# A change to a kernel

A Trainium2 kernel in Tile for eight cores. Each change is traced through the code before it is run; then its result is given, and at the end why.

## The inputs

From the reference program:

~~~python
kernel_name = 'mk_vit_tower_d1_tok_img512_r4_bfeb8d'
~~~

The reference program's inputs, by name, type and shape, before any split over the cores:

~~~text
x: bfloat16 [64, 1, 128, 128]
L0_tok_W1_w: bfloat16 [128, 256]
L0_tok_W1_b: bfloat16 [128]
L0_tok_W1_sw: bfloat16 [128, 256]
L0_tok_W1_sb: bfloat16 [128]
L0_tok_W2_w: bfloat16 [128, 256]
L0_tok_W2_b: bfloat16 [128]
L0_tok_W2_sw: bfloat16 [128, 256]
L0_tok_W2_sb: bfloat16 [128]
L0_tok_W3_w: bfloat16 [128, 128]
L0_tok_W3_b: bfloat16 [128]
L0_tok_eps_in1: bfloat16 [256]
L0_tok_eps_out1: bfloat16 [128]
L0_tok_eps_in2: bfloat16 [256]
L0_tok_eps_out2: bfloat16 [128]
L0_attn_W_qkv: bfloat16 [128, 256]
L0_attn_W_proj: bfloat16 [128, 128]
L0_attn_b_proj: bfloat16 [128]
L0_ffn_expert_sel: bfloat16 [32, 128]
L0_ffn_keys: bfloat16 [32, 128, 128]
L0_ffn_values: bfloat16 [32, 128, 128]
~~~

## The kernel

This version passes the check below.

~~~python
import math
import numpy as np
import concourse.bass as bass
from concourse import mybir
BF = mybir.dt.bfloat16
F32 = mybir.dt.float32
AF = mybir.ActivationFunctionType
ALU = mybir.AluOpType
AX = mybir.AxisListType
TABLES = ("center", "mean", "pos_n", "pe_c", "ind_b", "swap", "live", "blk", "pos_p0", "pos_p1", "pe")
def input_shard_spec():
    return {"x": (("core_a", "core_b", "hbm"), None, None, None)}
def _constants():
    import ml_dtypes
    L, EMB = 64, 128
    pos = np.arange(L, dtype=np.float32)[:, None]
    div = np.exp(np.arange(0, EMB, 2, dtype=np.float32) * np.float32(-math.log(10000.0) / EMB))
    ang = (pos * div).astype(np.float32)
    pe = np.stack([np.sin(ang), np.cos(ang)], axis=-1).reshape(L, EMB).astype(np.float32)
    def halves(a):
        hi = a.astype(ml_dtypes.bfloat16).astype(np.float32)
        return np.concatenate([hi, a - hi], axis=0)
    k = np.arange(128)
    row, col = k[:, None], k[None, :]
    same = (row // 32) == (col // 32)
    t = {}
    t["center"] = np.eye(128) - 1.0 / 128
    t["mean"] = np.full((128, 128), 1.0 / 128)
    t["pos_n"] = (row % 64) == (col % 64)
    t["pos_p0"], t["pos_p1"] = ((row % 64) == ((2 * col + i) % 64) for i in range(2))
    t["pe"] = halves(pe)
    t["pe_c"] = halves(pe - pe.mean(axis=1, keepdims=True))
    live = same & (row % 32 < 16)
    t["live"] = live
    t["ind_b"] = (live & (col % 32 == 17)) | ((row == col) & (row % 32 == 16))
    t["swap"] = 2.0 * ((row == col) & (row % 32 < 16)) - 1.0 * (same & (row % 32 == 17) & (col % 32 == 16)) \
        - 1.0 * (same & (row % 32 == 16) & (col % 32 == 17))
    t["blk"] = (row // 64) == (col % 32 // 16)
    bf = np.concatenate([np.asarray(t[n], np.float32) for n in TABLES], axis=1)
    f32c = np.concatenate([(row % 32 == 16), np.broadcast_to(128.0 * np.arange(1, 33), (128, 32)),
                           128.0 * (row % 32 + 1)], axis=1).astype(np.float32)
    return f32c, bf.astype(ml_dtypes.bfloat16)
def kernel(tc, ins, outs):
    nc = tc.nc
    ins = {k: v[tuple(slice(None) for _ in v.shape)] for k, v in ins.items()}
    out = outs[0][tuple(slice(None) for _ in outs[0].shape)]
    f32c, bfc = _constants()
    f32_d = nc.inline_tensor(f32c, name="cf32")
    bf_d = nc.inline_tensor(bfc, name="cbf")
    NE, NS = 32, 12
    PSUM = bass.MemoryType.PSUM
    NoSync = mybir.DependencyInfo(mybir.DependencyClass.NoSync, mybir.DependencyReason.DATA)
    def after(later, earlier):
        tc.add_manual_dep(later.ins, earlier.ins.name, NoSync, reason="order")
    pe_last = []
    def mmul(**kw):
        pe_last[:] = [nc.tensor.matmul(**kw)]
        return pe_last[0]
    def transpose(**kw):
        pe_last[:] = [nc.tensor.transpose(**kw)]
        return pe_last[0]
    def warm(n, bank, rhs=None, cols=512):
        for _ in range(n):
            mm = nc.tensor.matmul(out=bank[:, 0:cols], lhsT=ones[:, 0:128], rhs=ones[:, 0:cols] if rhs is None else rhs, start=True, stop=True)
            if pe_last:
                after(mm, pe_last[0])
            pe_last[:] = [mm]
    with (
        tc.tile_pool(name="const", bufs=1) as cp,
        tc.tile_pool(name="act", bufs=1) as ap,
        tc.tile_pool(name="work", bufs=2) as wp,
    ):
        last = {}
        def load(eng, o, i):
            ins_ = eng.dma_start(out=o, in_=i)
            if id(eng) in last:
                after(ins_, last[id(eng)])
            last[id(eng)] = ins_
            return ins_
        SP, ACT, POOL = nc.sync, nc.scalar, nc.gpsimd
        cb = cp.tile([128, len(TABLES) * 128], BF, name="cb")
        T = {n: cb[:, i * 128:(i + 1) * 128] for i, n in enumerate(TABLES)}
        idt = cp.tile([128, 128], BF, name="idt")
        ident = idt[:]
        ones = cp.tile([128, 512], BF, name="ones")
        nc.vector.memset(ones[:], 1.0)
        nc.gpsimd.memset(ident, 0.0)
        xs = ap.tile([128, 8, 8, 16], BF, name="xs")
        eps = cp.tile([128, 6], BF, name="eps")
        bias = cp.tile([128, 6], BF, name="bias")
        brow = cp.tile([128, 128], BF, name="brow")
        wsb = cp.tile([128, 4, 256], BF, name="wsb")
        w3 = cp.tile([128, 128], BF, name="w3")
        wpn = cp.tile([128, 128], BF, name="wpn")
        wqkv = cp.tile([128, 256], BF, name="wqkv")
        sel = cp.tile([32, 128], BF, name="sel")
        cf = cp.tile([128, 34], F32, name="cf")
        keys = cp.tile([128, NE, 128], BF, name="keys")
        vals = cp.tile([128, NE, 128], BF, name="vals")
        load(SP, xs[:].rearrange("p a b c -> p (a b c)"), ins["x"].flatten().rearrange("(p f) -> p f", p=128))
        for i in range(2):
            load(SP, eps[:, 4 + i:5 + i], ins[f"L0_tok_eps_out{i + 1}"].unsqueeze(1))
            load(POOL, eps[:, 2 * i:2 * i + 2], ins[f"L0_tok_eps_in{i + 1}"].rearrange("(h p) -> p h", h=2))
        ident_ = nc.gpsimd.affine_select(out=ident, in_=ident, compare_op=ALU.not_equal, fill=1.0, base=0, pattern=[[-1, 128]],
                                         channel_multiplier=1)
        after(ident_, last[id(POOL)])
        last[id(POOL)] = ident_
        for j, n in enumerate(("L0_tok_W1_sw", "L0_tok_W2_sw", "L0_tok_W1_w", "L0_tok_W2_w")):
            load(SP, wsb[:, j, :], ins[n])
        for i, n in ((0, "L0_tok_W1_b"), (2, "L0_tok_W1_sb"), (4, "L0_tok_W3_b"), (5, "L0_attn_b_proj")):
            load(POOL, bias[:, i:i + 1], ins[n].unsqueeze(1))
        nc.gpsimd.memset(brow[:], 0.0)
        perm = cp.tile([128, 4, 2, 16], BF, name="perm")
        for g in range(2):
            nc.gpsimd.tensor_copy(out=perm[:, :, g, :], in_=ident[:, g * 64:(g + 1) * 64].rearrange("p (r d) -> p r d", r=4))
        load(SP, w3[:], ins["L0_tok_W3_w"])
        for i, n in ((1, "L0_tok_W2_b"), (3, "L0_tok_W2_sb")):
            load(SP, bias[:, i:i + 1], ins[n].unsqueeze(1))
        load(SP, cb[:, 0:512], bf_d[:, 0:512])
        load(SP, wqkv[:], ins["L0_attn_W_qkv"])
        load(SP, cf[:], f32_d[:, :])
        load(SP, wpn[:], ins["L0_attn_W_proj"])
        load(SP, sel[:], ins["L0_ffn_expert_sel"])
        load(SP, cb[:, 512:], bf_d[:, 512:])
        for i, n in enumerate(("L0_tok_W3_b", "L0_attn_b_proj")):
            load(POOL, brow[i:i + 1, :], ins[n].unsqueeze(0))
        for i in range(4):
            e = slice(8 * i, 8 * i + 8)
            load(SP, keys[:, e], ins["L0_ffn_keys"][e].rearrange("e d h -> d e h"))
        for i in range(4):
            e = slice(8 * i, 8 * i + 8)
            load(SP, vals[:, e], ins["L0_ffn_values"][e].rearrange("e h d -> h e d"))
        kf, vf = keys[:].rearrange("p e h -> p (e h)"), vals[:].rearrange("p e h -> p (e h)")
        col_b, code_row, code_col = cf[:, 0:1], cf[0:1, 1:33], cf[:, 33:34]
        nc.scalar.preload_act_table_set("sqrt_and_others")
        epsc = cp.tile([128, 2], F32, name="epsc")
        nc.vector.memset(epsc[:, 0:1], 1e-5)
        nc.vector.memset(epsc[:, 1:2], 1e-18)
        zT = ap.tile([128, 512], BF, name="zT")
        w3T = cp.tile([128, 128], BF, name="w3T")
        w3c = cp.tile([128, 128], BF, name="w3c")
        bc = cp.tile([128, 2], F32, name="bc")
        with tc.tile_pool(name="ps1", bufs=1, space=PSUM) as pp:
            psw = pp.tile([128, 2, 2, 128], BF, name="psw")
            pw = [pp.tile([128, 2, 128], BF, name=f"pw{i}") for i in range(2)]
            pgi = [[pp.tile([128, 256], F32, name="pgi00")], []]
            pts = [pp.tile([128, 4, 64, 2], BF, name=f"pxt{half}") for half in range(2)]
            pgi[0].append(pp.tile([128, 256], F32, name="pgi01"))
            bank = pp.tile([128, 512], F32, name="bank")
            warm(5, bank)
            ab = wp.tile([128, 6], F32, name="ab")
            sg = wp.tile([128, 6], F32, name="sg")
            fn = cp.tile([128, 6], F32, name="fn")
            xj = ap.tile([128, 8, 8, 16], BF, name="xj")
            xjs = [nc.vector.tensor_copy(out=xj[:, half * 4:half * 4 + 4],
                                         in_=xs[:, :, half * 4:half * 4 + 4, :].rearrange("p y j x -> p j y x")) for half in range(2)]
            def noise(c, prev=None):
                op_ = nc.vector.scalar_tensor_tensor(out=ab[:, c], in0=eps[:, c], scalar=-1.0, in1=eps[:, c], op0=ALU.mult, op1=ALU.max)
                if prev:
                    after(op_, prev)
                sg_ = nc.vector.tensor_scalar(out=sg[:, c], in0=eps[:, c], scalar1=0.0, scalar2=2.0, op0=ALU.is_ge, op1=ALU.mult)
                after(sg_, op_)
                root = nc.scalar.activation(out=ab[:, c], in_=ab[:, c], func=AF.Sqrt)
                f_ = nc.vector.scalar_tensor_tensor(out=fn[:, c], in0=sg[:, c], scalar=-1.0, in1=ab[:, c], op0=ALU.add, op1=ALU.mult)
                return root, sg_, f_
            _, sg_, _ = noise(slice(4, 6), xjs[0])
            after(xjs[1], sg_)
            swo = cp.tile([128, 2, 256], BF, name="swo")
            for i in range(2):
                prev = nc.vector.tensor_scalar(out=swo[:, i], in0=wsb[:, i], scalar1=fn[:, 4 + i:5 + i], scalar2=None, op0=ALU.mult)
            cps = []
            xT = ap.tile([128, 2, 64, 8], BF, name="xT")
            for half in range(2):
                pt = pts[half]
                for jj in range(4):
                    mmul(out=pt[:, jj].rearrange("p a b -> p (a b)"), lhsT=xj[:, half * 4 + jj].rearrange("p y x -> p (y x)"),
                         rhs=ident, is_transpose=True, start=True, stop=True)
                cps.append(nc.scalar.copy(
                    out=xT[:, :, :, half * 4:half * 4 + 4].rearrange("p h b j -> p j b h"), in_=pt[:]))
            for i in range(2):
                root, sg_, fin = noise(slice(2 * i, 2 * i + 2), prev)
                after(root, cps[i])
            tblm = nc.scalar.preload_act_table_set("mish")
            after(tblm, root)
            wT = cp.tile([128, 2, 2, 128], BF, name="wT")
            wn = cp.tile([128, 2, 2, 128], BF, name="wn")
            for i in range(2):
                for ph in range(2):
                    transpose(out=psw[:, i, ph, :], in_=swo[:, i, ph * 128:(ph + 1) * 128], identity=ident)
            for i in range(2):
                for ph in range(2):
                    transpose(out=pw[i][:, ph, :], in_=wsb[:, 2 + i, ph * 128:(ph + 1) * 128], identity=ident)
            warm(2, bank)
            bn = cp.tile([128, 2], F32, name="bn")
            prev = sg_
            for i in range(2):
                cp_ = nc.vector.tensor_copy(out=wT[:, i], in_=pw[i][:])
                after(cp_, prev)
                for ph in range(2):
                    wn_ = nc.vector.scalar_tensor_tensor(out=wn[:, i, ph], in0=psw[:, i, ph], scalar=fn[:, 2 * i + ph:2 * i + ph + 1],
                                                   in1=wT[:, i, ph], op0=ALU.mult, op1=ALU.add)
                prev = nc.vector.scalar_tensor_tensor(out=bn[:, i:i + 1], in0=bias[:, 2 + i:3 + i], scalar=fn[:, 4 + i:5 + i],
                                                      in1=bias[:, i:i + 1], op0=ALU.mult, op1=ALU.add)
                after(prev, wn_)
            mish = None
            pgi[1] = [pp.tile([128, 256], F32, name=f"pgi1{i}", tag=f"pxt{i}") for i in range(2)]
            p3 = pp.tile([128, 264], F32, name="p3", tag="pw1")
            for hf in range(2):
                cols = slice(hf * 256, hf * 256 + 256)
                for i in range(2):
                    for ph in range(2):
                        mmul(out=pgi[hf][i][:], lhsT=wn[:, i, ph, :], rhs=xT[:, ph, hf * 32:(hf + 1) * 32].rearrange("p b j -> p (b j)"),
                             start=(ph == 0), stop=(ph == 1))
                m = wp.tile([128, 256], F32, name="m")
                mish = nc.scalar.activation(out=m[:], in_=pgi[hf][0][:], func=AF.Mish, bias=bn[:, 0:1])
                z_ = nc.vector.scalar_tensor_tensor(out=zT[:, cols], in0=pgi[hf][1][:], scalar=bn[:, 1:2], in1=m[:], op0=ALU.add, op1=ALU.mult)
                if hf == 0:
                    mmul(out=p3[:, 128:256], lhsT=w3[:], rhs=T["center"], start=True, stop=True)
                    mmul(out=p3[:, 0:128], lhsT=w3[:], rhs=ident, start=True, stop=True)
                    mmul(out=p3[:, 256:258], lhsT=T["center"], rhs=bias[:, 4:6], start=True, stop=True)
                    after(nc.vector.tensor_copy(out=w3c[:], in_=p3[:, 128:256]), prev)
            nc.vector.tensor_copy(out=bc[:], in_=p3[:, 256:258])
            nc.vector.tensor_tensor(out=bc[:, 1:2], in0=bc[:, 0:1], in1=bc[:, 1:2], op=ALU.add)
            after(nc.vector.tensor_copy(out=w3T[:], in_=p3[:, 0:128]), z_)
            warm(3, bank)
        wq = cp.tile([128, 2, 4, 32], BF, name="wq")
        nc.gpsimd.memset(wq[:], 0.0)
        w4 = wqkv[:].rearrange("p (d c g r) -> p d c g r", d=16, c=2, g=2)
        for g in range(2):
            nc.gpsimd.tensor_copy(out=wq[:, g, :, 0:16].rearrange("p r d -> p d r"), in_=w4[:, :, 0, g, :])
        wv = cp.tile([128, 2, 4, 16], BF, name="wv")
        for g in range(2):
            nc.gpsimd.tensor_copy(out=wv[:, g].rearrange("p r d -> p d r"), in_=w4[:, :, 1, g, :])
        vbd = ap.tile([128, 8, 4, 2, 16], BF, name="vbd")
        nc.gpsimd.memset(vbd[:], 0.0)
        w = ap.tile([128, 4, NE], BF, name="w")
        tbl1 = nc.scalar.preload_act_table_set("natural_log_exp_and_others")
        after(tbl1, mish)
        yT = ap.tile([128, 512], BF, name="yT")
        xnT = ap.tile([128, 512], BF, name="xnT")
        atT = ap.tile([128, 512], BF, name="atT")
        wTm = ap.tile([128, 512], BF, name="wTm")
        pick = ap.tile([128, 2, NE], BF, name="pick")
        code = ap.tile([1, 2, 2, NE], BF, name="code")
        top = ap.tile([1, 2, NE], BF, name="top")
        ids = ap.tile([1, 2, NE], mybir.dt.int32, name="ids")
        count = ap.tile([1, 2], F32, name="count")
        every = [ap.tile([128, 8, 258 - 2 * i], BF, name=f"every{i}") for i in range(2)]
        mine = [ap.tile([128, 258 - 2 * i], BF, name=f"mine{i}") for i in range(2)]
        nc.gpsimd.memset(mine[0][:, 256:258], 0.0)
        wprT = cp.tile([128, 128], BF, name="wprT")
        wp2 = cp.tile([128, 2, 128], BF, name="wp2")
        wpc, wpr = wp2[:, 0], wp2[:, 1]
        selT = cp.tile([128, 32], BF, name="selT")
        ov = out.rearrange("b s d -> (b s) d").rearrange("(r h p t) d -> h p r (t d)", r=8, h=2, t=2)
        def layernorm(hc, bcol_, dst, tag):
            s = wp.tile([128, 256], BF, name=f"s{tag}")
            nc.scalar.activation(out=s[:], in_=hc[:, 0:256], func=AF.Square, bias=bcol_)
            mmul(out=hc[:, 256:512], lhsT=T["mean"], rhs=s[:], start=True, stop=True)
            rs = wp.tile([128, 256], F32, name=f"rs{tag}")
            ln = nc.scalar.activation(out=rs[:], in_=hc[:, 256:512], func=AF.Ln, bias=epsc[:, 0:1])
            after(ln, tbl1)
            nc.scalar.activation(out=rs[:], in_=rs[:], func=AF.Exp, scale=-0.5)
            nc.vector.scalar_tensor_tensor(out=dst, in0=hc[:, 0:256], scalar=bcol_, in1=rs[:], op0=ALU.add, op1=ALU.mult)
            return hc[:, 256:512]
        def prepare():
            p4 = qp.tile([128, 160], F32, name="p4", tag="q")
            mmul(out=p4[:, 0:128], lhsT=wpn[:], rhs=perm[:].rearrange("p r g d -> p (r g d)"), start=True, stop=True)
            mmul(out=p4[:, 128:160], lhsT=sel[:], rhs=ident[0:32, 0:32], start=True, stop=True)
            nc.vector.tensor_copy(out=wprT[:], in_=p4[:, 0:128])
            nc.vector.tensor_copy(out=selT[:], in_=p4[:, 128:160])
            p5 = qp.tile([128, 2, 128], F32, name="p5", tag="q")
            mmul(out=p5[:, 0], lhsT=wprT[:], rhs=T["center"], start=True, stop=True)
            mmul(out=p5[:, 1], lhsT=wprT[:], rhs=ident, start=True, stop=True)
            nc.vector.tensor_copy(out=wp2[:], in_=p5[:])
        first, late, sent, spare = [], [], [], []
        order = {}
        def half(hf):
            cols = slice(hf * 256, hf * 256 + 256)
            pos2 = T["pos_n"].unsqueeze(1).to_broadcast([128, 2, 128])
            p1 = qp.tile([128, 512], F32, name="p1", tag="q")
            mmul(out=p1[:, 0:256], lhsT=T["pe_c"], rhs=pos2, start=True, stop=False)
            mmul(out=p1[:, 0:256], lhsT=w3c[:], rhs=zT[:, cols], start=False, stop=True)
            yield
            xh = xnT[:, cols]
            var = layernorm(p1, bc[:, 0:1], xh, "a")
            yield
            vm = wp.tile([128, 4], F32, name="vm")
            nc.vector.tensor_reduce(out=vm[:], in_=var.rearrange("p (b t) -> p b t", b=4), axis=AX.X, op=ALU.max)
            bm2 = wp.tile([128, 4], F32, name="bm2")
            nc.vector.tensor_scalar(out=bm2[:], in0=vm[:], scalar1=1e-5, scalar2=None, op0=ALU.add)
            nc.vector.reciprocal(out=bm2[:], in_=bm2[:])
            nc.vector.scalar_tensor_tensor(out=bm2[:], in0=vm[:], scalar=128.0, in1=bm2[:], op0=ALU.mult, op1=ALU.mult)
            pq = qp.tile([128, 2, 256], F32, name="pq", tag="q")
            for g in range(2):
                mmul(out=pq[:, g], lhsT=wq[:, g].rearrange("p r d -> p (r d)"), rhs=xh, start=(g == 0), stop=False,
                                 skip_group_check=True)
            sq = wp.tile([128, 2, 256], BF, name="sq")
            nc.scalar.activation(out=sq[:], in_=pq[:], func=AF.Square, bias=col_b)
            yield
            pv = qp.tile([128, 512], F32, name="pv", tag="q")
            s8 = sq[:].rearrange("p g (b u t) -> p (g b) u t", b=4, u=8)
            for u in range(8):
                mmul(out=pv[:, 256:320].rearrange("p (a t) -> p a t", a=8), lhsT=T["live"], rhs=s8[:, :, u, :],
                                 start=(u == 0), stop=(u == 7))
            for g in range(2):
                mmul(out=pq[:, g], lhsT=T["ind_b"], rhs=sq[:, g], start=False, stop=True, skip_group_check=True)
            red = wp.tile([128, 8], F32, name="red")
            nc.vector.tensor_reduce(out=red[:], in_=pv[:, 256:320].rearrange("p (a t) -> p a t", a=8), axis=AX.X, op=ALU.add)
            B = wp.tile([128, 2, 256], BF, name="B")
            b_ = nc.scalar.copy(out=B[:], in_=pq[:])
            if hf == 1:
                order["B"] = b_
            yield
            c = wp.tile([128, 2, 4], F32, name="c")
            nc.vector.tensor_tensor(out=c[:], in0=red[:].rearrange("p (g b) -> p g b", g=2),
                                    in1=bm2[:].unsqueeze(1).to_broadcast([128, 2, 4]), op=ALU.mult)
            nc.scalar.activation(out=c[:], in_=c[:], func=AF.Ln, bias=epsc[:, 1:2])
            c_ = nc.scalar.activation(out=c[:], in_=c[:], func=AF.Exp, scale=0.5)
            if hf == 0:
                after(order["B"], c_)
            pA = qp.tile([128, 512], F32, name="pA", tag="q")
            mmul(out=pA[:], lhsT=T["swap"], rhs=B[:].rearrange("p g t -> p (g t)"), start=True, stop=True)
            yield
            for b in range(4):
                for g in range(2):
                    mmul(out=pv[g * 64:(g + 1) * 64, b * 64:(b + 1) * 64],
                                     lhsT=xnT[:, (4 * hf + b) * 64:(4 * hf + b + 1) * 64],
                                     rhs=wv[:, g].rearrange("p r d -> p (r d)"), start=True, stop=True)
            pvv = pv[:, 0:256].rearrange("p (b r d) -> p b r d", b=4, r=4)
            nc.vector.tensor_scalar(out=c[:], in0=c[:], scalar1=1e-10, scalar2=0.01, op0=ALU.add, op1=ALU.mult)
            nc.vector.reciprocal(out=c[:], in_=c[:])
            A = wp.tile([128, 2, 256], BF, name="A")
            A_ = nc.vector.tensor_tensor(out=A[:].rearrange("p g (b t) -> p (g b) t", b=4), in0=pA[:].rearrange("p (a t) -> p a t", t=64),
                                    in1=c[:].rearrange("p g b -> p (g b)").unsqueeze(2).to_broadcast([128, 8, 64]), op=ALU.mult)
            order["A"] = A_
            yield
            for g in range(2):
                h = slice(64 * g, 64 * g + 64)
                after(nc.vector.tensor_copy(out=vbd[h, 4 * hf:4 * hf + 4, :, g, :], in_=pvv[h]), order["A"])
            eS = wp.tile([128, 4, 4, 64], BF, name="eS")
            pn = qp.tile([128, 2, 256], F32, name="pn", tag="q")
            spare[:] = [pn[:].rearrange("p a t -> p (a t)")]
            for rr in range(2):
                S = S2[hf][:, :, 0:256]
                for r2 in range(2):
                    r = 2 * rr + r2
                    for b in range(4):
                        for g in range(2):
                            mmul(out=S[g * 64:(g + 1) * 64, r2, b * 64:(b + 1) * 64], lhsT=A[r * 32:(r + 1) * 32, g, b * 64:(b + 1) * 64],
                                             rhs=B[r * 32:(r + 1) * 32, g, b * 64:(b + 1) * 64], start=True, stop=True,
                                             tile_position=(r * 32, g * 64))
                nc.scalar.activation(out=eS[:, 2 * rr:2 * rr + 2].rearrange("p r b t -> p r (b t)"), in_=S, func=AF.Exp)
                yield
                for r in range(2 * rr, 2 * rr + 2):
                    mmul(out=pn[r * 32:(r + 1) * 32, 1], lhsT=T["blk"][:, 0:32], rhs=eS[:, r].rearrange("p b t -> p (b t)"),
                                     start=True, stop=True, tile_position=(0, r * 32))
            for r in range(4):
                for b in range(4):
                    mmul(out=pn[r * 32:(r + 1) * 32, 0, b * 64:(b + 1) * 64], lhsT=vbd[:, 4 * hf + b, r].rearrange("p g d -> p (g d)"),
                                     rhs=eS[:, r, b, :], start=True, stop=True, tile_position=(0, r * 32))
            rd = wp.tile([128, 256], F32, name="rd")
            nc.scalar.activation(out=rd[:], in_=pn[:, 1], func=AF.Ln)
            nc.scalar.activation(out=rd[:], in_=rd[:], func=AF.Exp, scale=-1.0)
            yield
            nc.vector.tensor_tensor(out=atT[:, cols], in0=pn[:, 0], in1=rd[:], op=ALU.mult)
            yield
            p2 = qp.tile([128, 512], F32, name="p2", tag="q")
            mmul(out=p2[:, 0:256], lhsT=T["pe_c"], rhs=pos2, start=True, stop=False)
            mmul(out=p2[:, 0:256], lhsT=w3c[:], rhs=zT[:, cols], start=False, stop=False)
            mmul(out=p2[:, 0:256], lhsT=wpc, rhs=atT[:, cols], start=False, stop=True)
            yield
            yh = yT[:, cols]
            layernorm(p2, bc[:, 1:2], yh, "b")
            yield
            for t in range(2):
                tk = bass.ds(hf * 256 + t, 128, step=2)
                acc = pout[:, 2 * hf + t, :]
                for i, (l, r) in enumerate(((T[f"pos_p{t}"], T["pe"]), (ones[:, 0:128], brow[:]), (zT[:, tk], w3T[:]), (atT[:, tk], wpr))):
                    prev = pe_last[0]
                    mm = mmul(out=acc, lhsT=l, rhs=r, start=not first, stop=False, skip_group_check=True)
                    after(mm, prev)
                    if first:
                        after(mm, first[0])
                    else:
                        first.append(mm)
            yield
            pl, pm = (qp.tile([128, 2, 32], F32, name=n, tag="q") for n in ("pl", "pm"))
            for t in range(2):
                for o in (pl, pm):
                    mmul(out=o[:, t, :], lhsT=yT[:, (2 * hf + t) * 128:(2 * hf + t + 1) * 128], rhs=selT[:], start=True, stop=True)
            m8 = wp.tile([128, 2, 8], F32, name="m8")
            ge = wp.tile([128, 2, 32], BF, name="ge")
            for t in range(2):
                x_ = nc.vector.max(out=m8[:, t, :], in_=pl[:, t, :])
                if hf == 1:
                    after(x_, order["ge"])
            ge_ = nc.vector.tensor_tensor(out=ge[:], in0=pl[:], in1=m8[:, :, 1:2].to_broadcast([128, 2, 32]), op=ALU.is_ge)
            if hf == 0:
                order["ge"] = ge_
            else:
                after(ge_, order["ids"])
            ex = wp.tile([128, 2, 32], F32, name="ex")
            nc.scalar.activation(out=ex[:], in_=pm[:], func=AF.Exp, scale=-1.0)
            nc.vector.tensor_scalar(out=ex[:], in0=ex[:], scalar1=1e18, scalar2=1.0, op0=ALU.min, op1=ALU.add)
            nc.scalar.activation(out=ex[:], in_=ex[:], func=AF.Ln)
            nc.scalar.activation(out=ex[:], in_=ex[:], func=AF.Exp, scale=-1.0)
            yield
            pk = qp.tile([128, 512], F32, name="pk", tag="q")
            for t in range(2):
                mmul(out=pk[0:1, 0:NE], lhsT=ones[:, 0:1], rhs=ge[:, t], start=(t == 0), stop=(t == 1))
            nc.vector.scalar_tensor_tensor(out=code[:, hf, 0], in0=pk[0:1, 0:NE], scalar=0.0, in1=code_row, op0=ALU.is_gt, op1=ALU.mult)
            yield
            def weigh(prev):
                w_ = nc.vector.tensor_tensor(out=w[:, 2 * hf:2 * hf + 2], in0=ge[:], in1=ex[:], op=ALU.mult)
                after(w_, prev)
                if hf == 0:
                    order["ids"] = prev
                    order["w"] = w_
            ranked(hf, 0, weigh)
            yield
            pwt = qp.tile([128, 256], F32, name="pwt", tag="q")
            for t in range(2):
                for r in range(4):
                    mmul(out=pwt[r * 32:(r + 1) * 32, t * 128:(t + 1) * 128], lhsT=w[:, 2 * hf + t], rhs=ident, start=True, stop=True,
                         tile_position=(0, r * 32))
            nc.scalar.copy(out=wTm[:, cols], in_=pwt[:])
            picked(hf, 0)
            yield
            some = wp.tile([1, NE], F32, name="some")
            nc.vector.tensor_scalar(out=some[:], in0=code[:, hf, 0], scalar1=1.0, scalar2=None, op0=ALU.min)
            nc.vector.tensor_reduce(out=count[:, hf:hf + 1], in_=some[:], axis=AX.X, op=ALU.add)
            if hf == 1:
                nc.vector.tensor_tensor(out=mine[0][0:1, 256:257], in0=count[:, 0:1], in1=count[:, 1:2], op=ALU.max)
            yield
        def ranked(hf, k, meanwhile=None):
            for i in (2 * k, 2 * k + 1):
                src, dst = (code[:, hf, j % 2] for j in (i, i + 1))
                if i == 2:
                    nc.vector.match_replace(out=src, in_to_replace=top[:, hf, 8:16], in_values=dst, imm_value=0.0)
                m = top[:, hf, 8 * i:8 * i + 8]
                nc.vector.max(out=m, in_=src)
                i_ = nc.vector.tensor_scalar(out=ids[:, hf, 8 * i:8 * i + 8], in0=m, scalar1=-128.0, scalar2=0.0, op0=ALU.add, op1=ALU.max)
                if i == 0 and meanwhile:
                    meanwhile(i_)
                if i % 2 == 0:
                    nc.vector.match_replace(out=dst, in_to_replace=m, in_values=src, imm_value=0.0)
        def picked(hf, k):
            r = slice(16 * k, 16 * k + 16)
            pb = qp.tile([128, 16], F32, name="pb", tag="q")
            mmul(out=pb[:], lhsT=ones[0:1, 0:128], rhs=top[:, hf, r], start=True, stop=True)
            nc.vector.tensor_scalar(out=pick[:, hf, r], in0=pb[:], scalar1=code_col, scalar2=None, op0=ALU.is_equal)
        def experts(hf, lo, hi, late):
            cols = slice(hf * 256, hf * 256 + 256)
            for e in range(lo, hi, 4):
                _, regs = nc.values_load_multi_w_load_instructions(
                    ids[0:1, hf, e:e + 4], engines=[mybir.EngineType.PE], min_val=0, max_val=128 * (NE - 1),
                    skip_runtime_bounds_check_because="each is 128 times the number of an expert in use, or 0")
                rls = []
                for p in range(2):
                    ph_ = qp.tile([128, 2, 256], F32, name="ph_", tag="q")
                    for i in range(2):
                        mmul(out=ph_[:, i], lhsT=kf[:, bass.ds(regs[2 * p + i], 128)], rhs=yT[:, cols], start=True, stop=True)
                    rl = wp.tile([128, 2, 256], BF, name="rl", bufs=4)
                    nc.scalar.activation(out=rl[:], in_=ph_[:], func=AF.Relu)
                    rls.append(rl)
                if e % 8 == 0:
                    pwb = [S2[0][:, p].rearrange("p (i t) -> p i t", i=2) for p in range(2)]
                else:
                    pwb = [qp.tile([128, 2, 256], F32, name="pwb", tag="q")[:] for p in range(2)]
                for i in range(2):
                    for p in range(2):
                        r = slice(32 * p, 32 * p + 32)
                        mm = mmul(out=pwb[p][:, i], lhsT=pick[r, hf, e + 2 * p + i:e + 2 * p + i + 1].to_broadcast([32, 128]),
                                  rhs=wTm[r, cols], start=True, stop=True, tile_position=(r.start, 0))
                for p in range(2):
                    hw = wp.tile([128, 2, 256], BF, name="hw", bufs=6)
                    nc.vector.tensor_tensor(out=hw[:], in0=pwb[p], in1=rls[p][:], op=ALU.mult)
                    late.append((hf, regs[2 * p:2 * p + 2], hw))
                while len(late) > 2:
                    values(late.pop(0), mm)
                    yield
                if e == lo:
                    yield
        def values(job, mm=None):
            hf, ofs, hw = job
            for i in range(2):
                for t in range(2):
                    m = mmul(out=pout[:, 2 * hf + t, :], lhsT=hw[:, i, bass.ds(t, 128, step=2)], rhs=vf[:, bass.ds(ofs[i], 128)],
                             start=False, stop=True, skip_group_check=True)
                    if mm is not None:
                        after(m, mm)
        with tc.tile_pool(name="ps2", bufs=4, space=PSUM, reuse_waits="tile") as qp, \
                tc.tile_pool(name="ps2s", bufs=1, space=PSUM, reuse_waits="tile") as sp:
            S2 = [sp.tile([128, 2, 512], F32, name=f"S{i}") for i in range(2)]
            pout = S2[1][:, 0].rearrange("p (t d) -> p t d", t=4)
            bank = S2[1][:, 1]
            gens = [half(0), half(1)]
            WARM = [2, 3, 1, 1, 2, 1, 2, 1, 1, 2, 2, 0, 1]
            def copy_out(i):
                nc.scalar.copy(out=mine[i][:, 0:256], in_=pout[:, 2 * i:2 * i + 2, :].rearrange("p t d -> p (t d)"))
            def send(cc, i):
                cc.remote_dma_broadcast_einops(every[i][:], mine[i][:], remote_sem=cc.sems[i], repeat="R p f -> S p R f")
                cc.wait_inc(cc.sems[i], 16, acquire=[every[i][:]])
                nc.sync.dma_start(out=ov[i], in_=every[i][:, :, 0:256])
            shared = [every[0][:], every[1][:]]
            with tc.collective(replica_groups=[list(range(8))], shared_outs=shared, sems=2) as cc:
                for n, k in enumerate(WARM):
                    if n == 1:
                        prepare()
                    for g in gens:
                        next(g)
                    if n in (6, 7):
                        warm(k, spare[0], cols=256)
                    else:
                        warm(k, bank)
                next(gens[0])
                warm(2, bank, cols=256)
                warm(1, bank, kf[:, bass.ds(0, 256, step=16)], cols=256)
                next(gens[0])
                warm(1, bank, vf[:, bass.ds(0, 256, step=16)], cols=256)
                next(gens[0])
                warm(1, bank, cols=256)
                next(gens[1])
                next(gens[0])
                warm(1, bank, cols=256)
                next(gens[1])
                between = [1, 1, 0, 1]
                for i in range(2):
                    for _ in experts(i, 0, NS, late):
                        if between:
                            next(gens[between.pop(0)], None)
                        if late[0][0] == 1 and i == 1 and not sent:
                            sent.append(1)
                            copy_out(0)
                            send(cc, 0)
                for job in late:
                    values(job)
                copy_out(1)
                send(cc, 1)
            most = ap.tile([1, 1], mybir.dt.int32, name="most")
            nc.vector.tensor_reduce(out=most[:], in_=every[0][0:1, :, 256:257].rearrange("p r o -> p o r"), axis=AX.X, op=ALU.max)
            over = nc.values_load(most[0:1, 0:1], min_val=0, max_val=NE, skip_runtime_bounds_check_because="a count of at most 32 experts")
            with tc.If(over > NS, preferred_fallthrough_block=False):
                more = []
                for i in range(2):
                    ranked(i, 1)
                    picked(i, 1)
                    for _ in experts(i, NS, NE, more):
                        pass
                for job in more:
                    values(job)
                with tc.collective(replica_groups=[list(range(8))], shared_outs=shared, sems=2) as cc:
                    for i in range(2):
                        copy_out(i)
                        send(cc, i)
~~~

## The check

Each version is built for the chip and then run in the instruction-level simulator with its race detector on. The run must end, and the outputs must be finite and agree with the reference within bounds. A version can fail by a data race, a semaphore race, a deadlock, NaN or inf, wrong values, a read of memory that it has not written, or a refusal by the build. The simulator fills memory that was never written with NaN and refuses most reads of bytes that still belong to an earlier tile. Tile gives a tile its slot at its first write; tiles of one tag take their slots in the order in which the code first writes them, while other ready work may be reordered; a deadlock over slots is found when the kernel is built.

## Change 1, to the kernel above

~~~diff
--- before.py
+++ after.py
@@ -47,7 +47,7 @@
     f32c, bfc = _constants()
     f32_d = nc.inline_tensor(f32c, name="cf32")
     bf_d = nc.inline_tensor(bfc, name="cbf")
-    NE, NS = 32, 12
+    NE, NS = 32, 4
     PSUM = bass.MemoryType.PSUM
     NoSync = mybir.DependencyInfo(mybir.DependencyClass.NoSync, mybir.DependencyReason.DATA)
     def after(later, earlier):
@@ -527,6 +527,8 @@
                 next(gens[1])
                 between = [1, 1, 0, 1]
                 for i in range(2):
+                    while i == 1 and between:
+                        next(gens[between.pop(0)], None)
                     for _ in experts(i, 0, NS, late):
                         if between:
                             next(gens[between.pop(0)], None)
~~~

### Trace

1. Hunk 1: `NE, NS = 32, 12` becomes `32, 4`. It alters the ranges of `experts(i, 0, NS, late)` and `experts(i, NS, NE, more)`, the test `over > NS`, and so the traffic on tag `q`, `rl`, `hw`, `S2[0]` and `pout`. Hunk 2: before `experts(1, ...)`, the rest of `between` is spent on `next(gens[...])`. It moves the tail of `half(0)` and `half(1)`: `pwt`, `pb`, `wTm`, `pick`, `count`, `mine[0][0:1, 256:257]`.

2. Yields. `half` has 18: after p1 (1), first layernorm (2), sq (3), B (4), pA (5), A (6), the two score rounds (7, 8), rd (9), atT (10), p2 (11), second layernorm (12), pout (13), ex (14), code (15), ranked (16), wTm and picked (17), count (18). `WARM` has 13 entries, so both generators stand at 13. The lines after it take gen 0 to 17 and gen 1 to 15.

3. Old trips: experts(0) at e = 0, 4, 8 yields 1 + 2 + 2 = 5 times, enough for the four entries of `between`. New: only e = 0 runs, two jobs enter `late`, `len(late) > 2` is false, and `if e == lo` yields once. Gen 1 goes to 16 and `[1, 0, 1]` remains.

4. Does experts(1) then read `ids`, `pick` or `wTm` before they are written? The new `while` runs at i = 1: gen 1 to 17 (`nc.scalar.copy(out=wTm[:, cols]`, `picked(1, 0)`), gen 0 to 18 (`count[:, 0:1]`), gen 1 to 18 (`mine[0][0:1, 256:257]`). All are traced ahead of experts(1). No generator is pushed past 18.

5. The send. experts(1), e = 0: `late` holds 4 jobs. After the first pop `late[0][0]` is 0, so nothing is sent; after the second it is 1, and `copy_out(0)`, `send(cc, 0)` run. Both hf 0 jobs are in `pout` by then, and column 256 of `mine[0]` was written in step 4. The third yield finds `sent` filled. The two remaining jobs precede `copy_out(1)`.

6. Slots of tag `q` (4): ph_, ph_ for hf 0; then pwt, pb; then ph_, ph_ for hf 1. At e = 0 `pwb` is `S2[0]`, which takes none. Each is released by one Relu, copy or is_equal that waits on no later q tile. `rl` has 4 buffers for 4 tiles, `hw` has 6 for 4. No slot cycle appears.

7. `S2[0]` is now rewritten by hf 1 right after hf 0. The multiplies into `hw` read it first, and these are accesses to one tile whose dependencies are tracked; the old order also put hf 0 e = 8 before hf 1 e = 0.

8. The fallback becomes likelier: any count above 4 enters the `If`. `most` is a maximum over all eight gathered counts, so every core branches alike. Is it complete? Fast ids are 0..3. `ranked(hf, 0)` filled ids 0..15 and `picked(hf, 0)` filled pick 0..15, so 4..15 exist; `ranked(i, 1)` and `picked(i, 1)` supply 16..31. In i = 2, src = code 0 and dst = code 1: code 1 lacks the first eight, and the replacement by `top[8:16]` leaves code 0 without sixteen. The ranking is right. Unused entries give id max(-128, 0) = 0 and a pick of zero, since `code_col` starts at 128.

9. Fallback tiles: e = 4, 12, 20, 28 use ph_, ph_, pwb, pwb, exactly four slots; pwb first needs a slot after the Relus can free ph_. e = 8, 16, 24 use `S2[0]`. The loop ends at e = 28 reading ids 28..31, in bounds.

10. Does `pout` keep its partial sums after `copy_out`? Its bank is `S2[1][:, 0]`, and `warm` writes `S2[1][:, 1]`. The Trainium skill's PSUM page says bits are cleared over the 2 KiB bank of a `first_mm` matmul and that ScalarE or VectorE accesses do not change them. The only start=True for `pout` is the first one, so later `start=False` products add.

11. The second send overwrites `mine` and `every`. `acquire=[every[i][:]]` and `shared_outs=shared` stand at the second collective as at the first, and the second store to `ov[i]` reads the newly received `every[i]`. Its handshake internals are not printed.

12. The riskiest new access is the read of `mine[0]` column 256 by the early send; the `while` that takes gen 1 to 18 closes it. The heavier fallback remains the residual risk, its indices closing in step 8. Forecast: the version should finish with the right values.

Verdict before the run: it passes the check (chance of passing: 73 in 100).

### Result

The version passed the check.

## Why change 1 passed

A near version read memory that it had not written, or went out of bounds:

~~~text
concourse.bass_interp.WorkerFailure: Worker process crashed during simulation: 1 (exit code 1), 2 (exit code 1), 3 (exit code 1), 4 (exit code 1), 5 (exit code 1), 6 (exit code 1), 7 (exit code 1), 8 (exit code 1)
Worker 1 raised RuntimeError: Attempt to read data for sbuf tensor pick_280 (id: 46) accessed memory that's uninitialized
(The other workers' errors are in this exception's `raised`, and on stderr.)
~~~

From that version to this one:

~~~diff
--- before.py
+++ after.py
@@ -528,4 +528,6 @@
                 between = [1, 1, 0, 1]
                 for i in range(2):
+                    while i == 1 and between:
+                        next(gens[between.pop(0)], None)
                     for _ in experts(i, 0, NS, late):
                         if between:
~~~

With `NS = 4` the easiest place to break is the tail of the two generators. `experts(0, 0, 4, late)` makes one trip at e = 0 and yields once, so the loop body spends one entry of `between = [1, 1, 0, 1]`: gen 1 goes from 15 to 16. The stage that writes `wTm[:, cols]` and calls `picked(1, 0)` for hf 1 is still untraced then.

The added `while i == 1 and between:` spends the other three entries before `experts(1, ...)`: gen 1 to 17 (writes `pick[:, 1, 0:16]` and `wTm`), gen 0 to 18, gen 1 to 18 (writes `count` and `mine[0][0:1, 256:257]`).

The near version differs by those two lines alone. Without them, `experts(1, ...)` first yields after its matmuls with `lhsT=pick[r, hf, ...]` are traced, so they precede the write of `pick` in the code. The message names exactly that tensor: `pick_280` "accessed memory that's uninitialized".

The deciding rule comes from the code and the message: a dependency on a write exists only if the write is traced before the read.

Counts above 4 go to the `If` fallback, whose `pick[:, hf, 4:16]` the same `picked(hf, 0)` filled.

On a chip. No chip run of this version is shown, and a pass in the simulator leaves that open.

The trace in hindsight. Steps 3 and 4 decided it: one yield from `experts(0, ...)`, then three entries spent ahead of `experts(1, ...)`, so `pick` and `wTm` of hf 1 exist before their readers. Step 12 names the `mine[0]` column as "The riskiest new access"; the near run failed earlier, on `pick`, though the same `while` closes both.

Step 9 holds: e = 4, 12, 20, 28 each take two `ph_` and two `pwb`, four tiles of tag `q`. It leaves out the `pb` of `picked`, which comes just before fallback e = 4; the `is_equal` that reads `pb` waits on no later tile of the tag, so no cycle results.

Step 11 leaves the second collective's handshake on unprinted lines. The pass settles the slot question for the build; whether the run entered the `If` is not shown.

To carry over. When a loop that advances generators between its trips is shortened, count its yields against the pending stages, and check that every stage writing an operand (here `pick` and `wTm`) is still traced before the reader.
